# A change to a kernel

A Trainium2 kernel in raw Bass for eight cores. Each change is traced through the code before it is run; then its result is given, and at the end why.

## The inputs

From the reference program:

~~~python
kernel_name = 'mk_hybrid_d1_jaxref_r8_25d5ce'
~~~

The reference program's inputs, by name, type and shape, before any split over the cores:

~~~text
L0_attn_a_x: float32 [2, 1024, 128]
L0_attn_a_w_qkv: float32 [8, 16, 48]
L0_attn_a_w_proj: float32 [8, 16, 16]
L0_attn_a_b_proj: float32 [128]
L0_attn_b_ln1_g: float32 [128]
L0_attn_b_ln1_b: float32 [128]
L0_attn_b_w_qkv: float32 [128, 384]
L0_attn_b_b_qkv: float32 [384]
L0_attn_b_w_out: float32 [128, 128]
L0_attn_b_b_out: float32 [128]
L0_attn_b_ln2_g: float32 [128]
L0_attn_b_ln2_b: float32 [128]
L0_attn_b_w1: float32 [128, 512]
L0_attn_b_b1: float32 [512]
L0_attn_b_w2: float32 [512, 128]
L0_attn_b_b2: float32 [128]
L0_ffn_router_w: float32 [8, 128]
L0_ffn_w1: float32 [8, 512, 128]
L0_ffn_b1: float32 [8, 512]
L0_ffn_w2: float32 [8, 128, 512]
L0_ffn_b2: float32 [8, 128]
~~~

## The kernel

This version passes the check below. Parts that the changes do not touch are left out, as marked.

~~~python
from contextlib import ExitStack
import numpy as np
import concourse.bass as bass
from concourse import mybir
F32 = mybir.dt.float32
F32R = mybir.dt.float32r
BF16 = mybir.dt.bfloat16
ALU = mybir.AluOpType
ACT = mybir.ActivationFunctionType
AX = mybir.AxisListType.X
P = 128
B, N, CORES = 2, 1024, 8
OWN = B * N // CORES
BK = 64
TQ = OWN + BK
NT = N // P
H, D = 16, 8
SCALE = float(D) ** -0.5
EPS = 1e-5
PAIRS, QUADS = H // 2, H // 4
E, FF = 8, 512
LATE_EXPERTS = 2
FC = FF // P
WINDOWS = OWN // BK
K_PARTS = (0, 0, 0, 1, 1, 2)
Q_PARTS = (0, 1, 2, 0, 1, 0)
NR = len(K_PARTS)
PAIR_ROWS = 2 * D
STACK = NR * PAIR_ROWS
MAX_PARTS = 2
MAXROWS = slice(STACK, STACK + MAX_PARTS)
OWN_AT = BK
COLS0 = ((0, OWN_AT, P), (1, OWN_AT + P, P), (2, 0, BK))
# ... lines 34 to 40 stand in the diff
LN1G, LN1B, LN2G, LN2B, BQ, BKC, B1C = 0, 1, 2, 3, 4, 5, 6
STEPS = NT
ON_CHIP = 4
THROUGH_DRAM = ((ON_CHIP, PAIRS),)
STACKS_IN = 16 * 6
MAX_AT = ((1, 4, 7, 11, 14), (2, 4, 8, 12, 14))
TURN_AT = (12, 11)
VALUES_AT = ((0, 5, 8, 12), (3, 6, 10, 11))
NORM_AT = 15
AHEAD_OF = ((1, 3), (1, 4), (2, 0), (2, 1), (2, 2))
FIRST_PAIR = {2: [("max", 1, 2)], 3: [("v", 0)], 4: [("max", 1, 3)], 6: [("max", 1, 4)], 8: [("v", 1)],
# ... lines 52 to 74 left out
AHEAD = [("max", 0, 0), ("max", 0, 1), ("all_k", 1), ("all_q",), ("less_k", 1, 0), ("less_k", 1, 1), ("max", 0, 2),
         ("less_q", 1), ("less_k", 2, 0), ("less_k", 2, 1), ("max", 0, 3), ("less_q", 2), ("max", 0, 4),
         ("stack",), ("turn", 0), ("max", 1, 0), ("max", 1, 1)]
MAIN = AHEAD + [x for p in range(PAIRS) for i in range(2 * STEPS) for x in extras(p, i)]
SLOTTED = [x for x in MAIN if x[0] in ("max", "turn", "norm", "kstack", "qstack")]
# ... lines 80 to 83 left out
def offsets(sizes):
    at, found = 0, {}
    for name, n in sizes.items():
        found[name] = (at, at + n)
        at += n
    return found, at
def build(nc, dram, out):
    with ExitStack() as ctx:
        def sb(name, shape, dt=F32, stack=ctx):
            return stack.enter_context(nc.sbuf_tensor(name, shape, dt))
        sems = {}
        def S(name):
            if name not in sems:
                sems[name] = ctx.enter_context(nc.semaphore(name))
            return sems[name]
        def packed(name, sizes, dt):
            found, total = offsets(sizes)
            whole = sb(name, [P, total], dt)
            return whole, {k: whole[:, a:b] for k, (a, b) in found.items()}
        first, c1 = packed("first", FIRST, F32)
        later, c2 = packed("later", LATER, F32)
        halves, c3 = packed("halves", HALVES, BF16)
        second, c4 = packed("second", SECOND, F32)
        selects, c5 = packed("selects", SELECTS, BF16)
# ... lines 108 to 114 stand in the diff
        identb, less = c3["identb"], c3["less"]
        lessk, lessq = (c3[k].rearrange("p (s m) -> p s m", s=2) for k in ("lessk", "lessq"))
        selk, selq = (c3[k].rearrange("p (s m) -> p s m", s=3) for k in ("selk", "selq"))
        SELK, SELQ = ({1: first_sel} | {p: c5[f"{name}{p}"].rearrange("p (s m) -> p s m", s=3) for p in range(2, ON_CHIP)}
                      for name, first_sel in (("selk", selk), ("selq", selq)))
        causal = c3["causal"]
        tri = c3["tri"].rearrange("p (a b) -> p a b", a=E)
        b2 = sb("b2", [E, P])
        X = sb("X", [P, NT, P])
        XN = sb("XN", [P, NT, P])
        HN = sb("HN", [P, 3, P])
        rs = sb("rs", [P, 3, H])
# ... lines 127 to 133 left out
        hbk = sb("hbk", [P, 1])
        hbv = sb("hbv", [P, P])
        warmth = sb("warmth", [P, 512], BF16)
        XT = sb("XT", [P, N])
# ... lines 138 to 140 left out
        with ExitStack() as one:
            KA = sb("KA", [P, PAIRS, N], BF16, one)
            QZ = sb("QZ", [P, PAIRS, 2, TQ], BF16, one)
            QH = sb("QH", [P, PAIRS, 2, BK], BF16, one)
            Vs = sb("Vs", [P, NT, H, D + 1], F32, one)
# ... lines 146 to 156 left out
        with ExitStack() as two:
            XH = sb("XH", [P, TQ], F32R, two)
            XL = sb("XL", [P, TQ], F32R, two)
            CB = sb("CB", [P, E, TQ], F32, two)
            L = sb("L", [P, 3, E], F32, two)
            beats = sb("beats", [P, 3, E, E], BF16, two)
            ties = sb("ties", [P, 3, E, E], BF16, two)
            rank = sb("rank", [P, 3, E], F32, two)
            lmax = sb("lmax", [P, 3], F32, two)
            apart = sb("apart", [P, 3], F32, two)
            ratios = sb("ratios", [P, 3], F32, two)
            comb = sb("comb", [P, 3, E], F32, two)
            cres = sb("cres", [P, 3, E], F32, two)
            combT = sb("combT", [E, TQ], F32, two)
            yw = [sb(f"yw{j}", [P, TQ], F32, two) for j in range(2)]
            acc = sb("acc", [P, TQ], F32, two)
            with ExitStack() as hidden:
# ... lines 174 to 183 stand in the diff
            OTb = sb("OTb", [P, 2, QUADS, P], F32, two)
            Gb = sb("Gb", [P, FC, OWN], F32, two)
        ps = ctx.enter_context(nc.psum_tensor("ps", [P, 8, 512], F32))
        SB, OB, MB = (0, 1, 2), 3, (4, 6)
        LAST = (6, 5, 7)
        BACK = (0, 6, 3)
        UB, YB, CBB, TB = (0, 1, 2, 3), (4, 5, 6, 7), 6, 7
        REST = slice(ON_CHIP * PAIR_ROWS, P)
        kst = nc.dram_tensor("kst", (3, PAIR_ROWS, PAIRS - ON_CHIP, N), BF16, kind="Internal").ap()
        qst = nc.dram_tensor("qst", (3, PAIR_ROWS, PAIRS - ON_CHIP, 2 * TQ), BF16, kind="Internal").ap()
        block = ctx.enter_context(nc.Block())
        LATE_TURNS = 2 * WINDOWS - 2
        WITH_HALO, ALONE = ((0, P), (1, P), (2, BK)), ((0, P), (1, P))
        NORM_TILES = dict(na=tuple((t, P) for t in range(NT)), n0=WITH_HALO, nb=WITH_HALO,
# ... lines 198 to 209 left out
        def norm_apply(ve, tag, x, dst, i, rstd_count):
            t, n = NORM_TILES[tag][i]
            ve.wait_ge(S("norm_rstd"), rstd_count)
            nc.vector.tensor_scalar(dst[0:n, t, :], x[0:n, t, :], mv[0:n, t, 0:1], rstd[0:n, t:t + 1],
                                    ALU.subtract, ALU.mult).then_inc(S(f"{tag}_normed"), 1)
        def of_x(t, n):
            return X[0:n, t, :]
        SUMS = dict(n0=(2, 4, 1), nb=(0, 1, 2), nb2=(0, 1), n1=(4, 5))
        def sums(tag):
            return lambda t, n: ps[0:n, SUMS[tag][t], 0:P]
        def put_residual(tag, src, t, n):
            nc.tensor.matmul(sums(tag)(t, n), ident[0:n, 0:n], src[0:n, t, :], start=True, stop=False, skip_group_check=True)
# ... lines 222 to 225 left out
        RSTD_AT = dict(na=0, n0=2, nb=3, nb2=5, n1=6)
# ... lines 227 to 237 left out
        def norm_guard(ve, lo, hi, moments, to, scale, eps):
            ve.wait_ge(S("norm_moments"), moments)
            nc.vector.tensor_scalar(to[:, lo:hi], mv[:, lo:hi, 1], scale, eps, ALU.mult, ALU.add).then_inc(S("norm_guarded"), 1)
# ... lines 241 to 243 left out
        def keep_warm(n, bank=5):
            for _ in range(n):
                nc.tensor.matmul(ps[:, bank, :], warmth[:, 0:P], warmth[:, :], start=True, stop=True)
        def turn(pe, src, cols, bank, normed):
            for i, (t, at, n) in enumerate(cols):
                pe.wait_ge(S(normed), i + 1)
                last = nc.tensor.transpose(ps[:, bank, at:at + n], src[0:n, t, :], ident[0:n, 0:n])
# ... lines 251 to 261 left out
        class Mixture:
            def __init__(self, m, number, cols, residual, normed, warm):
                self.m, self.r, self.cols, self.residual, self.normed, self.warm = m, number, cols, residual, normed, warm
                self.n = sum(n for _, _, n in cols)
# ... lines 266 to 270 left out
            def tensor(self, pe):
                n, e0 = self.n, self.e0
                def up(e):
                    for f in range(FC):
                        w = slice(f * P, (f + 1) * P)
                        if e:
                            pe.wait_ge(S("gelu_out"), FC * (e0 + e - 1) + f + 1)
# ... lines 278 to 283 left out
                        if (e, f) == COMBINE_AT:
                            pe.wait_ge(self.sem("weights"), 1)
                            for t, at, k in self.cols:
                                last = nc.tensor.transpose(ps[0:E, TB, at:at + k], comb[0:k, t, :], ident[0:k, 0:k])
                            last.then_inc(self.sem("combT_full"), 1)
                def down(e):
# ... lines 290 to 294 left out
                    def product(f, a, g, k):
                        return nc.tensor.matmul(y, a[:, e, 1, f * P:(f + 1) * P], g[e % 2][:, f, 0:n],
                                                start=(f == 0 and k == 0), stop=(f == FC - 1 and k == 2))
# ... lines 298 to 316 left out
                pe.wait_ge(S(self.residual), len(self.cols))
                for t, at, k in self.cols:
                    last = nc.tensor.transpose(ps[:, YB[0], at:at + k], X[0:k, t, :], ident[0:k, 0:k])
                last.then_inc(S("residual_turned"), 1)
                keep_warm(*self.warm)
                for i, (t, at, k) in enumerate(self.cols):
                    pe.wait_ge(S(self.normed), i + 1)
                    for bank in (CBB, TB):
                        last = nc.tensor.transpose(ps[:, bank, at:at + k], XN[0:k, t, :], ident[0:k, 0:k])
# ... lines 326 to 328 left out
                for t, at, k in self.cols:
                    last = nc.tensor.matmul(ps[0:k, CBB, t * E:(t + 1) * E], XT[:, at:at + k], rw, start=True, stop=True)
# ... lines 331 to 342 left out
                pe.wait_ge(S("gelu_out"), FC * (e0 + E))
                pe.wait_ge(self.sem("acc"), E - 1)
                for t, at, k in self.cols:
                    nc.tensor.matmul(sums("nb")(t, k), acc[:, at:at + k], ident, start=True, stop=False, skip_group_check=True)
                pe.wait_ge(S("y_weighed"), e0 + E)
                for t, at, k in self.cols:
                    nc.tensor.matmul(sums("nb")(t, k), yw[(E - 1) % 2][:, at:at + k], ident, start=False, stop=True,
                                     skip_group_check=True).then_inc(self.sem("y_turned"), 1)
            def scalar(self, act):
# ... lines 352 to 356 left out
                def gelu(e, f):
                    act.wait_ge(S("up_done"), FC * (e0 + e) + f + 1)
                    if e >= 2 and f == 0:
                        act.wait_ge(S("g_low"), 2 * (e0 + e) - 2)
                    nc.scalar.activation(G[e % 2][:, f, 0:n], ps[:, UB[f], 0:n], ACT.Gelu,
                                         bias=b1e[:, e, f:f + 1]).then_inc(S("gelu_out"), 1)
                def high(e, half):
                    f = 2 * half
                    act.wait_ge(S("gelu_out"), FC * (e0 + e) + f + 2)
# ... lines 366 to 369 left out
                for e in range(E):
                    for f in range(FC):
# ... lines 372 to 378 left out
            def vector(self, ve):
                n, e0 = self.n, self.e0
                ve.wait_ge(self.sem("turned"), 1)
                nc.vector.tensor_copy(XT[:, 0:n], ps[:, CBB, 0:n]).then_inc(self.sem("xt"), 1)
                ve.wait_ge(self.sem("xt"), 1)
                ve.wait_ge(self.sem("xh"), 1)
                nc.vector.tensor_tensor(XL[:, 0:n], XT[:, 0:n], XH[:, 0:n], ALU.subtract).then_inc(self.sem("xl"), 1)
                def high(e):
                    if e >= 2:
                        ve.wait_ge(S("down_done"), e0 + e - 1)
                    ve.wait_ge(S("gelu_out"), FC * (e0 + e) + 2)
                    nc.vector.tensor_copy(GH[e % 2][:, 0:2, 0:n], G[e % 2][:, 0:2, 0:n]).then_inc(S("g_high_first"), 1)
                def low(e, half):
                    f = slice(2 * half, 2 * half + 2)
# ... lines 393 to 402 left out
                def weigh(e):
# ... lines 404 to 407 left out
                    nc.vector.tensor_tensor(yw[e % 2][:, 0:n], ps[:, YB[e % len(YB)], 0:n], CB[:, e, 0:n], ALU.mult)\
# ... lines 409 to 412 left out
                for e in range(2, E):
# ... lines 414 to 418 left out
                    if e == 2:
                        ve.wait_ge(self.sem("bias_full"), 1)
                        ve.wait_ge(self.sem("xh"), 1)
                        nc.vector.tensor_tensor(acc[:, 0:n], acc[:, 0:n], ps[:, CBB, 0:n], ALU.add).then_inc(self.sem("acc0"), 1)
# ... lines 423 to 427 left out
            def route(self, ve, first_half, second_half):
# ... lines 429 to 434 left out
                nt = len(self.cols)
                ve.wait_ge(S("l_clear"), 1)
                ve.wait_ge(self.sem("logits"), 1)
                for t, _, k in self.cols:
# ... lines 439 to 441 left out
                mine = l.unsqueeze(3).broadcast_to([P, nt, E, E])
                theirs = l.unsqueeze(2).broadcast_to([P, nt, E, E])
                ve.wait_ge(done, filled)
                tied = step(nc.vector.tensor_tensor(tie, theirs, mine, ALU.is_equal))
                highest = step(nc.vector.tensor_reduce(lmax[:, 0:nt], l, AX, ALU.max))
                beaten = step(nc.vector.tensor_tensor(beat, theirs, mine, ALU.is_gt))
                ve.wait_ge(done, tied)
                lower = step(nc.vector.tensor_tensor(tie, tie, tri.unsqueeze(1).broadcast_to([P, nt, E, E]), ALU.mult))
                ve.wait_ge(done, highest)
                step(nc.vector.tensor_tensor(cres[:, 0:nt, :], l,
                                             lmax[:, 0:nt].unsqueeze(2).broadcast_to([P, nt, E]), ALU.subtract))
                ve.wait_ge(done, lower)
                beaten = step(nc.vector.tensor_tensor(beat, beat, tie, ALU.add))
                first_half[0]()
                ve.wait_ge(done, beaten)
                ranked = step(nc.vector.tensor_reduce(rank[:, 0:nt, :], beat, AX, ALU.add))
# ... lines 458 to 460 left out
                chosen = step(nc.vector.scalar_tensor_tensor(c, r, 1.0, cres[:, 0:nt, :], ALU.is_equal, ALU.mult))
                ve.wait_ge(done, chosen)
                apart_at = step(nc.vector.tensor_reduce(apart[:, 0:nt], c, AX, ALU.add))
# ... lines 464 to 467 left out
                total = step(nc.vector.tensor_scalar(lmax[:, 0:nt], ratio, 1.0, None, ALU.add))
                second = step(nc.vector.scalar_tensor_tensor(c, r, 1.0, ratio.unsqueeze(2).broadcast_to([P, nt, E]),
                                                             ALU.is_equal, ALU.mult))
# ... lines 471 to 473 left out
                both = step(nc.vector.scalar_tensor_tensor(c, r, 0.0, c, ALU.is_equal, ALU.add))
                ve.wait_ge(done, inverse)
                ve.wait_ge(done, both)
                nc.vector.tensor_tensor(c, c, lmax[:, 0:nt].unsqueeze(2).broadcast_to([P, nt, E]), ALU.mult)\
                  .then_inc(self.sem("weights"), 1)
            def sync(self, sp):
# ... lines 480 to 483 left out
                sp.dma_start(CB[:, :, 0:self.n], combs.unsqueeze(0).broadcast_to([P, E, self.n])).then_inc(self.sem("cb_in"), 16)
            def gpsimd(self, g):
                n, nt = self.n, len(self.cols)
# ... lines 487 to 490 left out
                for e in range(E - 1):
# ... lines 492 to 494 left out
                    nc.gpsimd.tensor_tensor(acc[:, 0:n], acc[:, 0:n], yw[e % 2][:, 0:n], ALU.add).then_inc(self.sem("acc"), 1)
# ... lines 496 to 498 left out
        def _(sp):
# ... lines 500 to 516 left out
            for a, b in THROUGH_DRAM:
                row = 0
                for part, groups in ((0, 3), (1, 2), (2, 1)):
                    rows = PAIR_ROWS * groups
                    sp.dma_start(KA[row:row + rows, a:b, :].rearrange("r a t -> r (a t)"),
                                 kst[part, :, a - ON_CHIP:b - ON_CHIP, :].rearrange("q a t -> q (a t)").unsqueeze(0)
                                 .broadcast_to([groups, PAIR_ROWS, (b - a) * N])).then_inc(S(f"stacks_in{a}"), 16)
# ... lines 524 to 545 left out
        def _(g):
            nc.gpsimd.memset(mhalf[:, :], -0.5).then_inc(S("consts_set"), 1)
            nc.gpsimd.memset(euler[:, :], float(np.e)).then_inc(S("consts_set"), 1)
# ... lines 549 to 551 left out
            nc.gpsimd.memset(Vs[:, :, :, D:D + 1], 1.0).then_inc(S("vs_set"), 1)
            def split_weights(e):
                g.wait_ge(S(f"w_in{e % 2}"), 16 * (e // 2 + 1))
                for i in range(4):
                    c = (slice(None), i // 2, slice(256 * (i % 2), 256 * (i % 2) + 256))
# ... lines 557 to 561 left out
            g.wait_ge(S("vs_set"), 1)
            nc.gpsimd.tensor_tensor(hbk[:, :], colb[:, BKC:BKC + 1], hm[:, 0:1], ALU.mult).then_inc(S("hbk_set"), 1)
            nc.gpsimd.tensor_scalar(hbv[:, :], bvb, hm[:, 1:2], None, ALU.mult).then_inc(S("hbv_set"), 1)
            for t, n in ((0, P), (1, P), (2, BK)):
                nc.gpsimd.tensor_tensor(X[0:n, t, :], X[0:n, t, :], bpa[0:n, :], ALU.add).then_inc(S("x_biased"), 1)
            for e in range(E - LATE_EXPERTS):
                split_weights(e)
            norm_power(g, 0, 3, RSTD_AT["n0"] + 1, rstd)
            nc.gpsimd.memset(L[:, :, :], 0.0).then_inc(S("l_clear"), 1)
            mix0.gpsimd(g)
# ... lines 572 to 585 stand in the diff
                v = Vb[:, w0:w1, :, 0:D]
                nc.gpsimd.tensor_tensor(v, v, bias.rearrange("p (h d) -> p h d", h=H).unsqueeze(1)
                                        .broadcast_to([P, w1 - w0, H, D]), ALU.add).then_inc(S("vb_out"), 1)
            g.wait_ge(S("m0_x"), 2)
            g.wait_ge(S("norm_rstd"), RSTD_AT["nb"] + 2)
            for t, n in ALONE:
                nc.gpsimd.tensor_scalar(XN[0:n, t, :], X[0:n, t, :], mv[0:n, t, 0:1], rstd[0:n, t:t + 1],
                                        ALU.subtract, ALU.mult).then_inc(S("nb_normed"), 1)
            g.wait_ge(S("nb_normed"), 2)
            nc.gpsimd.tensor_tensor(XN[:, 0:2, :], XN[:, 0:2, :], bob.unsqueeze(1).broadcast_to([P, 2, P]),
                                    ALU.add).then_inc(S("xn_biased"), 1)
            norm_power(g, 0, 2, RSTD_AT["nb2"] + 1, rstd)
            g.wait_ge(S("nb2_normed"), 2)
            nc.gpsimd.tensor_tensor(XN[:, 0:2, :], XN[:, 0:2, :], b2b.unsqueeze(1).broadcast_to([P, 2, P]),
                                    ALU.add).then_inc(S("xn_biased"), 1)
            g.wait_ge(S("xn_biased"), 2)
            nc.gpsimd.tensor_tensor(X[:, 0:2, :], X[:, 0:2, :], XN[:, 0:2, :], ALU.add).then_inc(S("x_plus"), 1)
# ... lines 603 to 605 left out
        def _(act):
            act.wait_ge(S("first_in"), 16)
            nc.scalar.activation(wq0, wq0, ACT.Copy, scale=SCALE).then_inc(S("wq0_scaled"), 1)
            act.wait_ge(S("second_in"), 16)
            nc.scalar.activation(wq, wq, ACT.Copy, scale=SCALE).then_inc(S("wq_scaled"), 1)
            act.wait_ge(S("na_turned"), 1)
            nc.scalar.activation(XT[:, 0:512], ps[:, 0, :], ACT.Copy).then_inc(S("xt_first"), 1)
            for stage in range(3):
                for i in range(2):
                    c = slice(512 * i, 512 * i + 512)
# ... lines 616 to 640 left out
            def v_out(i):
                act.wait_ge(S("vs_set"), 1)
                act.wait_ge(S("a_v"), i + 1)
                nc.scalar.activation(Vs[:, 4 * i:4 * i + 4, :, 0:D].rearrange("p m h d -> p (m h) d"),
                                     ps[:, OB, :].rearrange("p (m d) -> p m d", d=D), ACT.Copy).then_inc(S("v_out"), 1)
            def turned(p):
# ... lines 647 to 650 left out
                nc.scalar.activation(QZ[MAXROWS, p, :, 0:BK],
# ... lines 652 to 679 left out
            for t, at, n in COLS0:
                act.wait_ge(S("pv_done"), STEPS * QUADS)
                nc.scalar.activation(OT[:, QUADS - 1, at:at + n], ps[:, OB, at:at + n], ACT.Copy).then_inc(S("o_out"), 1)
            for t, at, n in COLS0:
                act.wait_ge(S("o_back"), t + 1)
                nc.scalar.activation(XT[:, at:at + n], ps[:, BACK[t], 0:n], ACT.Copy).then_inc(S("o_xt"), 1)
            nc.scalar.activation(warm[:, :], mhalf[:, 0:1], ACT.Gelu)
            copy_sums(act, "n0", X, "x1")
            mix0.scalar(act)
            nc.scalar.activation(warm[:, :], mhalf[:, 0:1], ACT.Exp)
            copy_sums(act, "nb", X, "m0_x")
            act.wait_ge(S("b_turned"), 1)
            nc.scalar.activation(XT[:, 0:TQ], ps[:, TB, 0:TQ], ACT.Identity, bias=colb[:, LN1B:LN1B + 1],
# ... lines 693 to 704 stand in the diff
            def b_pt(u):
                act.wait_ge(S("b_pturned"), u + 1)
                if u >= 4:
                    act.wait_ge(S("b_pv"), u - 3)
                nc.scalar.activation(PT[u % 4][:, :, :], ps[:, 4 + u % 2, :].rearrange("p (a n) -> p a n", a=4),
                                     ACT.Copy).then_inc(S("b_pt"), 1)
            def b_xt(t):
                act.wait_ge(S("ob_back"), t + 1)
                nc.scalar.activation(XT[:, t * P:(t + 1) * P], ps[:, 2 + t, 0:P], ACT.Copy).then_inc(S("ob_xt"), 1)
            def b_out(u):
                act.wait_ge(S("b_pv"), u + 1)
                w, i = u // 2, u % 2
                at = BK * (w % 2)
                nc.scalar.activation(OTb[:, w // 2, 2 * i:2 * i + 2, at:at + BK],
                                     ps[:, 6 + i, 0:2 * BK].rearrange("p (q n) -> p q n", q=2),
# ... lines 720 to 723 left out
            for w0, w1, scale in ((0, 1, hm[:, 1:2]), (1, WINDOWS, 1.0)):
                nc.scalar.activation(Vb[:, w0:w1, :, 0:D].rearrange("p w h d -> p (w h) d"),
                                     ps[:, 6, w0 * P:w1 * P].rearrange("p (m d) -> p m d", d=D), ACT.Copy,
                                     scale=scale).then_inc(S("vb_scaled"), 1)
            b_exp(1)
            for u in range(2 * WINDOWS):
                if u < LATE_TURNS:
                    b_pt(u)
                if u + 2 < 2 * WINDOWS:
# ... lines 733 to 735 left out
            b_out(2 * WINDOWS - 1)
# ... lines 737 to 741 left out
            nc.scalar.activation(XT[:, 0:OWN], ps[:, TB, 0:OWN], ACT.Identity, bias=colb[:, LN2B:LN2B + 1],
                                 scale=colb[:, LN2G:LN2G + 1]).then_inc(S("b2_xt"), 1)
            for f in range(FC):
                act.wait_ge(S("mlp_up"), f + 1)
                nc.scalar.activation(Gb[:, f, :], ps[:, f, 0:OWN], ACT.Gelu, bias=colb[:, B1C + f:B1C + f + 1])\
# ... lines 747 to 753 left out
        def _(ve):
# ... lines 755 to 769 left out
            nc.vector.tensor_copy(XT[:, 512:1024], ps[:, 1, :]).then_inc(S("xt_second"), 1)
# ... lines 771 to 775 left out
            def gather_halo(a, b):
                nc.vector.tensor_copy(QH[0:STACK, a:b, :, :], QZ[0:STACK, a:b, :, 0:BK]).then_inc(S("qh_out"), 1)
# ... lines 778 to 789 left out
            def head_norm(q, bank):
                ve.wait_ge(S("o_turned"), q + 1)
                for t0, t1, n in ((0, 2, P), (2, 3, BK)):
                    o = ps[0:n, bank, t0 * P:t1 * P].rearrange("p (t h c) -> p t h c", t=t1 - t0, h=4)
                    r = rs[0:n, t0:t1, 4 * q:4 * q + 4]
                    nc.vector.reciprocal(r, o[:, :, :, D]).then_inc(S("rs_ready"), 1)
                for i, (t0, t1, n) in enumerate(((0, 2, P), (2, 3, BK))):
# ... lines 797 to 799 left out
                    nc.vector.tensor_tensor(
                        HN[0:n, t0:t1, 32 * q:32 * q + 32].rearrange("p t (h d) -> p t h d", h=4), o[:, :, :, 0:D],
                        r.unsqueeze(3).broadcast_to([n, t1 - t0, 4, D]), ALU.mult).then_inc(S("o_normed"), 1)
            seen = 0
            for item in SLOTTED:
                bank = MB[slot_of(item)]
                if item[0] == "max":
# ... lines 807 to 818 left out
                    nc.vector.tensor_reduce(mx[:, p % 2, c:c + 1], ps[:, bank:bank + 2, :].rearrange("p a n -> p (a n)"),
                                            AX, ALU.max, negate=True).then_inc(S("max_done"), 1)
# ... lines 821 to 833 left out
            for t, _, n in COLS0:
                ve.wait_ge(S("o_turned"), QUADS + t)
                nc.vector.reciprocal(rs[0:n, t, 4 * QUADS - 4:4 * QUADS],
                                     ps[0:n, LAST[t], 0:P].rearrange("p (h c) -> p h c", h=4)[:, :, D]).then_inc(S("rs_ready"), 1)
            for t, _, n in COLS0:
                ve.wait_ge(S("rs_ready"), 2 * QUADS - 1 + t)
                nc.vector.tensor_tensor(
                    HN[0:n, t, P - 32:P].rearrange("p (h d) -> p h d", h=4),
                    ps[0:n, LAST[t], 0:P].rearrange("p (h c) -> p h c", h=4)[:, :, 0:D],
                    rs[0:n, t, 4 * QUADS - 4:4 * QUADS].unsqueeze(2).broadcast_to([n, 4, D]), ALU.mult).then_inc(S("o_normed"), 1)
            norm_vector(ve, "n0", X, XN, "a_projected", "x1")
            mix0.vector(ve)
            for i in range(3):
                ve.wait_ge(S("m0_y_turned"), i + 1)
                norm_moments(ve, "nb", sums("nb"), i)
            for i in range(3):
                norm_aggregate(ve, "nb", i)
            norm_guard(ve, 0, 3, norm_at["nb"] + 3, rstd2, 1.0 + EPS, EPS * EPS)
            norm_guard(ve, 0, 3, norm_at["nb"] + 3, rstd, 1.0, EPS)
            ve.wait_ge(S("norm_rstd"), RSTD_AT["nb"] + 1)
            for t, n in WITH_HALO:
                ve.wait_ge(S("m0_x"), t + 1)
# ... lines 856 to 868 stand in the diff
            def b_shift(u):
                ve.wait_ge(S("b_max"), u + 1)
                if u >= 4:
                    ve.wait_ge(S("b_pturned"), u - 3)
# ... lines 873 to 881 stand in the diff
                nc.vector.reciprocal(rs[:, t, :], o[:, :, D]).then_inc(S("b_inverse"), 1)
                ve.wait_ge(S("b_inverse"), t + 1)
                nc.vector.tensor_tensor(HN[:, t, :].rearrange("p (h d) -> p h d", h=H), o[:, :, 0:D],
                                        rs[:, t, :].unsqueeze(2).broadcast_to([P, H, D]), ALU.mult).then_inc(S("ob_normed"), 1)
            def b_pt(u):
                ve.wait_ge(S("b_pturned"), u + 1)
                ve.wait_ge(S("b_pv"), u - 3)
                nc.vector.tensor_copy(PT[u % 4][:, :, :], ps[:, 4 + u % 2, :].rearrange("p (a n) -> p a n", a=4))\
                  .then_inc(S("b_pt_late"), 1)
            for u in range(2 * WINDOWS):
                b_max(u)
                b_shift(u)
            for t, u in enumerate(range(LATE_TURNS, 2 * WINDOWS)):
# ... lines 895 to 900 left out
        def _(pe):
# ... lines 902 to 908 left out
            halo_and_rest = ps[:, 0:2, :].rearrange("p b n -> p (b n)")[:, 0:2 * TQ].rearrange("p (a n) -> p a n", a=2)[:, :, 0:BK]
            nc.tensor.transpose(halo_and_rest, XN[:, 2, :], ident)
            nc.tensor.transpose(ps[:, 0, TQ + BK:512], XN[:, 3, :], ident).then_inc(S("na_turned"), 1)
# ... lines 912 to 915 left out
            def first_of_k(i):
                pe.wait_ge(S(("xt_first", "xt_second")[i]), 1)
                nc.tensor.matmul(ps[0:STACK, 2 + i, :], wk0, XT[:, 512 * i:512 * i + 512], start=True, stop=True)\
                  .then_inc(S("k0_ready"), 1)
            def first_of_q(j):
                pe.wait_ge(S("wq0_scaled"), 1)
                nc.tensor.matmul(ps[0:STACK, 4 + j, 0:TQ], wq0[:, j, :], XT[:, 0:TQ], start=True, stop=True).then_inc(S("q0_ready"), 1)
            def less_k0(stage, i):
                pe.wait_ge(S("k0_copied"), 2 * (stage - 1) + i + 1)
                nc.tensor.matmul(ps[0:STACK, 2 + i, :], lessk[0:STACK, stage - 1, :],
                                 first_k[0:STACK, stage - 1, 512 * i:512 * i + 512],
                                 start=False, stop=True, skip_group_check=True).then_inc(S("k0_ready"), 1)
            def less_q0(stage, j):
                pe.wait_ge(S("q0_copied"), 2 * (stage - 1) + j + 1)
                nc.tensor.matmul(ps[0:STACK, 4 + j, 0:TQ], lessq[0:STACK, stage - 1, :], first_q[0:STACK, stage - 1, j, :],
                                 start=False, stop=True, skip_group_check=True).then_inc(S("q0_ready"), 1)
# ... lines 932 to 944 left out
            def do_all_k(i):
                nc.tensor.matmul(ps[:, i, :], wk, XT[:, 512 * i:512 * i + 512], start=True, stop=True).then_inc(S("k_ready"), 1)
            def do_all_q():
                pe.wait_ge(S("wq_scaled"), 1)
                pe.wait_ge(S("k0_copied"), 6)
                for j in range(2):
                    last = nc.tensor.matmul(ps[:, 2 + j, 0:TQ], wq[:, j * P:(j + 1) * P], XT[:, 0:TQ], start=True, stop=True)
                last.then_inc(S("q_ready"), 1)
            def do_less_k(stage, i):
                pe.wait_ge(S(f"k_copied{i}"), stage)
                nc.tensor.matmul(ps[:, i, :], less, partk[:, stage - 1, 512 * i:512 * i + 512],
                                 start=False, stop=True, skip_group_check=True).then_inc(S("k_ready"), 1)
            def do_less_q(stage):
                pe.wait_ge(S("q_copied"), stage)
                for j in range(2):
                    last = nc.tensor.matmul(ps[:, 2 + j, 0:TQ], less, partq[:, stage - 1, j, :],
                                            start=False, stop=True, skip_group_check=True)
# ... lines 962 to 975 left out
            def do_v(i):
                if i:
                    pe.wait_ge(S("v_out"), 1)
                for t in range(4):
                    m = 4 * i + t
                    last = nc.tensor.matmul(ps[:, OB, t * P:(t + 1) * P], XT[:, m * P:(m + 1) * P], wv, start=True, stop=True)
                last.then_inc(S("a_v"), 1)
            do_all_k(0)
            def slot_free(item):
                at = SLOTTED.index(item)
                if at < 2:
                    return
                before = SLOTTED[at - 2]
# ... lines 989 to 998 left out
            def do_max(p, c):
# ... lines 1000 to 1010 left out
                if c < 4:
                    at = OWN_AT + P * (c % 2)
                    q = QZ[0:STACK, p, c // 2, at:at + P]
# ... lines 1014 to 1020 left out
            def do_turn(p):
# ... lines 1022 to 1024 left out
                for c in range(5):
                    o = ps[MAXROWS, bank, c * P:(c + 1) * P] if c < 4 else ps[MAXROWS, bank + 1, 0:P]
                    last = nc.tensor.matmul(o, mparts[:, p % 2, c, :], identb, start=True, stop=True)
                last.then_inc(S("turned"), 1)
            def do_norm(q):
# ... lines 1030 to 1032 left out
                for t, at, n in COLS0:
                    last = nc.tensor.transpose(ps[0:n, bank, t * P:(t + 1) * P], OT[:, q, at:at + n], ident)
                last.then_inc(S("o_turned"), 1)
            def do_pv(q, k):
# ... lines 1037 to 1041 left out
                for h in range(4):
                    last = nc.tensor.matmul(ps[32 * h:32 * h + D + 1, OB, 0:TQ], Vs[:, k, 4 * q + h, :],
# ... lines 1044 to 1063 left out
            DO = dict(kstack=do_kstack, qstack=do_qstack, max=do_max, turn=do_turn, norm=do_norm, pv=do_pv, less_k=do_less_k, less_q=do_less_q,
                      stack=do_stack, v=do_v, all_k=do_all_k, all_q=do_all_q)
# ... lines 1066 to 1086 left out
            for i, (t, at, n) in enumerate(COLS0):
                pe.wait_ge(S("o_out"), QUADS + i)
                nc.tensor.transpose(ps[0:n, LAST[t], 0:P], OT[:, QUADS - 1, at:at + n], ident).then_inc(S("o_turned"), 1)
            put_residual("n0", X, *WITH_HALO[-1])
            for t, at, n in COLS0:
                pe.wait_ge(S("o_normed"), 2 * QUADS - 1 + t)
                nc.tensor.transpose(ps[:, BACK[t], 0:n], HN[0:n, t, :], ident[0:n, 0:n]).then_inc(S("o_back"), 1)
            keep_warm(1)
            pe.wait_ge(S("later_in"), 16)
            for t, at, n in COLS0:
                pe.wait_ge(S("o_xt"), t + 1)
                nc.tensor.matmul(sums("n0")(t, n), XT[:, at:at + n], wpa, start=False, stop=True, skip_group_check=True)\
                  .then_inc(S("a_projected"), 1)
            keep_warm(4)
            pe.wait_ge(S("small_in"), 16)
            mix0.tensor(pe)
            keep_warm(10, 3)
# ... lines 1104 to 1113 stand in the diff
                                            start=True, stop=True)
# ... lines 1115 to 1134 stand in the diff
                if u >= 2:
                    pe.wait_ge(S("b_pt"), u - 1)
                for a in range(4):
                    last = nc.tensor.transpose(ps[:, 4 + u % 2, a * P:(a + 1) * P], PB[u % 4][:, a, :], ident)
                last.then_inc(S("b_pturned"), 1)
            def b_values(u):
                w, i = u // 2, u % 2
                if u < LATE_TURNS:
                    pe.wait_ge(S("b_pt"), u + 1)
                else:
                    pe.wait_ge(S("b_pt_late"), u - LATE_TURNS + 1)
                if u == 0:
                    pe.wait_ge(S("vb_out"), 2)
# ... lines 1148 to 1159 stand in the diff
                    last = nc.tensor.transpose(ps[:, t, q * P:(q + 1) * P], OTb[:, t, q, :], ident)
                last.then_inc(S("ob_turned"), 1)
            def b_back(t):
                pe.wait_ge(S("ob_normed"), t + 1)
                nc.tensor.transpose(ps[:, 2 + t, 0:P], HN[:, t, :], ident).then_inc(S("ob_back"), 1)
                if t == 0:
                    pe.wait_ge(S("xn_biased"), 1)
                put_residual("nb2", XN, t, P)
            def b_project(t):
                pe.wait_ge(S("ob_xt"), t + 1)
                nc.tensor.matmul(sums("nb2")(t, P), XT[:, t * P:(t + 1) * P], wob, start=False, stop=True, skip_group_check=True)\
                  .then_inc(S("b_projected"), 1)
            for u in range(4):
                b_scores(u)
                if u == 1:
                    b_all_values()
            for u in range(2 * WINDOWS):
                b_turn(u)
                if u + 4 < 2 * WINDOWS:
                    b_scores(u + 4)
                if u == LATE_TURNS:
                    b_heads(0)
                if u:
                    b_values(u - 1)
            b_back(0)
            b_values(2 * WINDOWS - 1)
            b_heads(1)
            b_project(0)
            b_back(1)
            b_project(1)
            keep_warm(9, 6)
            turn(pe, HN, COLS1, TB, "nb2_normed").then_inc(S("b2_turned"), 1)
            keep_warm(3, 6)
            pe.wait_ge(S("b2_xt"), 1)
            for f in range(FC):
                nc.tensor.matmul(ps[:, f, 0:OWN], w1b[:, f * P:(f + 1) * P], XT[:, 0:OWN], start=True, stop=True).then_inc(S("mlp_up"), 1)
# ... lines 1196 to 1198 left out
            for f in range(FC):
                pe.wait_ge(S("mlp_gelu"), f + 1)
                for t in range(2):
                    ins = nc.tensor.matmul(sums("n1")(t, P), Gb[:, f, t * P:(t + 1) * P], w2b[:, f, :],
                                           start=False, stop=(f == FC - 1), skip_group_check=True)
                    if f == FC - 1:
# ... lines 1205 to 1207 left out
def kernel(**inputs):
# ... lines 1209 to 1211 left out
    a = {k: np.ascontiguousarray(v) for k, v in inputs.items()}
    f32, bf16 = np.float32, ml_dtypes.bfloat16
    def blockdiag(w):
        g, ci, co = w.shape
        full = np.zeros((g * ci, g * co), f32)
# ... lines 1217 to 1219 left out
    def rows(v):
        return np.broadcast_to(v, (P, v.shape[0]))
    def selector(parts, pair=1):
        full = np.zeros((P, 3, STACK), f32)
        for r, part in enumerate(parts):
            for i in range(PAIR_ROWS):
                full[PAIR_ROWS * pair + i, part, PAIR_ROWS * r + i] = 1
        return full.reshape(P, -1)
    def taking_off(parts):
        full = np.zeros((P, 2, STACK), f32)
        for r, part in enumerate(parts):
            for i in range(PAIR_ROWS * r, PAIR_ROWS * (r + 1)):
                full[i, :part, i] = -1
        return full.reshape(P, -1)
    wqkv = blockdiag(a["L0_attn_a_w_qkv"])
# ... lines 1235 to 1243 stand in the diff
    bq = a["L0_attn_b_b_qkv"]
    cols = [a["L0_attn_b_ln1_g"], a["L0_attn_b_ln1_b"], a["L0_attn_b_ln2_g"], a["L0_attn_b_ln2_b"],
            bq[0:P], bq[P:2 * P]] + [a["L0_attn_b_b1"][f * P:(f + 1) * P] for f in range(FC)]
    cols += [np.zeros(P, f32)] * (12 - len(cols))
    def pack(sizes, parts, dt):
        for name, n in sizes.items():
            assert parts[name].shape == (P, n), (name, parts[name].shape)
        return np.ascontiguousarray(np.concatenate([parts[k] for k in sizes], axis=1).astype(dt) if dt is bf16
                                    else np.concatenate([parts[k] for k in sizes], axis=1))
# ... lines 1253 to 1261 stand in the diff
                                  wq0=np.tile(wq[:, :, 0].reshape(P, 2, PAIR_ROWS), (1, 1, NR)).reshape(P, 2 * STACK)), f32),
        "second": pack(SECOND, dict(wq=wq.reshape(P, 2 * P), wk=wqkv[:, P:2 * P], wv=wqkv[:, 2 * P:]), f32),
        "halves": pack(HALVES, dict(identb=np.eye(P, dtype=f32), less=-np.eye(P, dtype=f32),
                                    lessk=taking_off(K_PARTS), lessq=taking_off(Q_PARTS),
                                    selk=selector(K_PARTS), selq=selector(Q_PARTS),
                                    causal=causal, tri=rows(np.tril(np.ones((E, E), f32), -1).reshape(-1))), bf16),
        "selects": pack(SELECTS, {f"{name}{p}": selector(parts, p) for p in range(2, ON_CHIP)
                                  for name, parts in (("selk", K_PARTS), ("selq", Q_PARTS))}, bf16),
        "b2": a["L0_ffn_b2"],
        "ones": np.ones((MAX_PARTS, PAIRS * N), bf16),
        "ffn_w": np.ascontiguousarray(np.stack(
            [a["L0_ffn_w1"].transpose(0, 2, 1),
             a["L0_ffn_w2"].reshape(E, P, FC, P).transpose(0, 3, 2, 1).reshape(E, P, FF)], axis=2)),
# ... lines 1275 to 1277 left out
    for c in range(CORES):
        row, start = c // (CORES // B), OWN * (c % (CORES // B))
        order = np.roll(np.arange(N), BK - start)
        order = np.concatenate([order[BK:TQ], order[0:BK], order[TQ:]])
        hm = np.ones((P, 2), f32)
        if start == 0:
            hm[:, 0] = 0
            hm[0:BK, 1] = 0
        in_maps.append({f"in_{k}": v for k, v in shared.items()}
                       | {"in_x": np.ascontiguousarray(x[row, order]), "in_later": pack(LATER, later | {"hm": hm}, f32)})
# ... lines 1288 to 1290 left out
    out = nc.dram_tensor("out", (OWN, P), F32, kind="ExternalOutput").ap()
    build(nc, dram, out)
    r = run_bass_kernel_spmd(nc, in_maps, core_ids=list(range(CORES)))
    return np.concatenate([r.results[c]["out"] for c in range(CORES)]).reshape(B, N, P)
~~~

## The check

Each version is built for the chip and then run in the instruction-level simulator with its race detector on. The run must end, and the outputs must be finite and agree with the reference within bounds. A version can fail by a data race, a semaphore race, a deadlock, NaN or inf, wrong values, a read of memory that it has not written, or a refusal by the build. The simulator fills memory that was never written with NaN and refuses most reads of bytes that still belong to an earlier tile.

## Change 1, to the kernel above

~~~diff
--- before.py
+++ after.py
@@ -34,7 +34,7 @@
 COLS1 = ((0, 0, P), (1, P, P))
 FIRST = dict(ident=P, wk0=STACK, wq0=2 * STACK)
 SECOND = dict(wq=2 * P, wk=P, wv=P)
-LATER = dict(wpa=P, bpa=P, rw=E, b1e=E * FC, colb=12, maskh=H, hm=2,
+LATER = dict(wpa=P, bpa=P, rw=E, b1e=E * FC, colb=12, mask4=4, hm=2,
              wqkvb=3 * P, bvb=P, bob=P, b2b=P, wob=P, w1b=FF, w2b=FC * P)
 HALVES = dict(identb=P, less=P, lessk=2 * STACK, lessq=2 * STACK, selk=3 * STACK, selq=3 * STACK, causal=P, tri=E * E)
 SELECTS = dict(selk2=3 * STACK, selq2=3 * STACK, selk3=3 * STACK, selq3=3 * STACK)
@@ -108,7 +108,7 @@
         ident, wk0 = c1["ident"], c1["wk0"]
         wq0 = c1["wq0"].rearrange("p (j m) -> p j m", j=2)
         wq, wk, wv = (c4[k] for k in SECOND)
-        wpa, bpa, rw, colb, maskh, hm = (c2[k] for k in ("wpa", "bpa", "rw", "colb", "maskh", "hm"))
+        wpa, bpa, rw, colb, mask4, hm = (c2[k] for k in ("wpa", "bpa", "rw", "colb", "mask4", "hm"))
         wqkvb, bvb, bob, b2b, wob, w1b = (c2[k] for k in ("wqkvb", "bvb", "bob", "b2b", "wob", "w1b"))
         w2b = c2["w2b"].rearrange("p (f c) -> p f c", c=P)
         b1e = c2["b1e"].rearrange("p (e f) -> p e f", f=FC)
@@ -174,10 +174,9 @@
                 G = [sb(f"G{j}", [P, FC, TQ], F32, hidden) for j in range(2)]
                 GH = [sb(f"GH{j}", [P, FC, TQ], F32R, hidden) for j in range(2)]
                 GL = [sb(f"GL{j}", [P, FC, TQ], F32R, hidden) for j in range(2)]
-            QF = sb("QF", [P, OWN], F32, two)
-            QM = sb("QM", [P, WINDOWS, H, BK], F32, two)
+            QM = sb("QM", [P, WINDOWS, 4, BK], F32, two)
             KT = sb("KT", [P, TQ], F32, two)
-            Vb = sb("Vb", [P, WINDOWS, H, 32], F32, two)
+            Vb = sb("Vb", [P, WINDOWS, H, D + 1], F32, two)
             PB = [sb(f"PB{j}", [P, 4, P], F32, two) for j in range(4)]
             PT = [sb(f"PT{j}", [P, 4, P], F32, two) for j in range(4)]
             mxb = sb("mxb", [P, 4, PAIRS // 2], F32, two)
@@ -572,14 +571,7 @@
             norm_power(g, 0, 3, RSTD_AT["nb"] + 1, rstd2)
             norm_power(g, 0, 3, RSTD_AT["nb"] + 2, rstd)
             g.wait_ge(S("later_in"), 16)
-            nc.gpsimd.memset(Vb[:, :, :, :], 0.0).then_inc(S("vb_zero"), 1)
-            g.wait_ge(S("vb_zero"), 1)
             nc.gpsimd.memset(Vb[:, :, :, D:D + 1], 1.0).then_inc(S("vb_set"), 1)
-            g.wait_ge(S("bq_out"), 1)
-            for w, h in ((1, slice(8, H)), (2, slice(0, H)), (3, slice(0, H))):
-                nh = h.stop - h.start
-                nc.gpsimd.tensor_tensor(QM[:, w, h, :], QF[:, w * BK:(w + 1) * BK].unsqueeze(1).broadcast_to([P, nh, BK]),
-                                        maskh[:, h].unsqueeze(2).broadcast_to([P, nh, BK]), ALU.mult).then_inc(S("qm_late"), 1)
             g.wait_ge(S("hbv_set"), 1)
             g.wait_ge(S("vb_scaled"), 2)
             for w0, w1, bias in ((0, 1, hbv), (1, WINDOWS, bvb)):
@@ -693,12 +685,8 @@
                                  scale=colb[:, LN1G:LN1G + 1]).then_inc(S("b_xt"), 1)
             act.wait_ge(S("b_k"), 1)
             act.wait_ge(S("hbk_set"), 1)
-            nc.scalar.activation(KT[:, 0:BK], ps[:, 1, 0:BK], ACT.Identity, bias=hbk[:, 0:1], scale=hm[:, 0:1]).then_inc(S("bk_out"), 1)
-            nc.scalar.activation(KT[:, BK:P], ps[:, 1, BK:P], ACT.Identity, bias=colb[:, BKC:BKC + 1]).then_inc(S("bk_out"), 1)
-            act.wait_ge(S("b_k"), 2)
-            nc.scalar.activation(KT[:, P:TQ], ps[:, 4, P:TQ], ACT.Identity, bias=colb[:, BKC:BKC + 1]).then_inc(S("bk_out"), 1)
-            act.wait_ge(S("b_q"), 2)
-            nc.scalar.activation(QF[:, :], ps[:, 5, 0:OWN], ACT.Identity, bias=colb[:, BQ:BQ + 1]).then_inc(S("bq_out"), 1)
+            nc.scalar.activation(KT[:, 0:BK], ps[:, 4, 0:BK], ACT.Identity, bias=hbk[:, 0:1], scale=hm[:, 0:1]).then_inc(S("bk_out"), 1)
+            nc.scalar.activation(KT[:, BK:TQ], ps[:, 4, BK:TQ], ACT.Identity, bias=colb[:, BKC:BKC + 1]).then_inc(S("bk_out"), 1)
             def b_exp(u):
                 act.wait_ge(S("b_shifted"), u + 1)
                 nc.scalar.activation(PB[u % 4][:, :, :], PB[u % 4][:, :, :], ACT.Exp).then_inc(S("b_exp"), 1)
@@ -856,13 +844,12 @@
                 nc.vector.tensor_scalar(HN[0:n, t, :], X[0:n, t, :], mv[0:n, t, 0:1], rstd2[0:n, t:t + 1],
                                         ALU.subtract, ALU.mult).then_inc(S("nb1_normed"), 1)
             ve.wait_ge(S("b_q"), 1)
-            def spread(w, i):
-                h = slice(8 * i, 8 * i + 8)
-                q = ps[:, 3, w * BK:(w + 1) * BK].unsqueeze(1).broadcast_to([P, 8, BK])
-                nc.vector.scalar_tensor_tensor(QM[:, w, h, :], q, colb[:, BQ:BQ + 1], maskh[:, h].unsqueeze(2).broadcast_to([P, 8, BK]),
-                                               ALU.add, ALU.mult).then_inc(S("qm_early"), 1)
+            def spread(w):
+                q = ps[:, 5, w * BK:(w + 1) * BK].unsqueeze(1).broadcast_to([P, 4, BK])
+                nc.vector.scalar_tensor_tensor(QM[:, w, :, :], q, colb[:, BQ:BQ + 1], mask4.unsqueeze(2).broadcast_to([P, 4, BK]),
+                                               ALU.add, ALU.mult).then_inc(S("qm_out"), 1)
             def scores_of(u):
-                return ps[:, u % 4, :].rearrange("p (a n) -> p a n", n=P)
+                return ps[:, 0:4, (u % 4) * P:(u % 4 + 1) * P]
             def b_max(u):
                 ve.wait_ge(S("b_scored"), u + 1)
                 nc.vector.tensor_reduce(mxb[:, u % 4, :], scores_of(u), AX, ALU.max).then_inc(S("b_max"), 1)
@@ -873,9 +860,8 @@
                 nc.vector.tensor_tensor(PB[u % 4][:, :, :], scores_of(u),
                                         mxb[:, u % 4, :].unsqueeze(2).broadcast_to([P, 4, P]),
                                         ALU.subtract).then_inc(S("b_shifted"), 1)
-            spread(0, 0)
-            spread(0, 1)
-            spread(1, 0)
+            for w in range(WINDOWS):
+                spread(w)
             def b_norm(t):
                 ve.wait_ge(S("ob_turned"), t + 1)
                 o = ps[:, t, :].rearrange("p (h c) -> p h c", h=H)
@@ -1104,10 +1090,8 @@
             turn(pe, HN, COLS0, TB, "nb1_normed").then_inc(S("b_turned"), 1)
             keep_warm(3, 3)
             pe.wait_ge(S("b_xt"), 1)
-            nc.tensor.matmul(ps[:, 1, 0:P], wqkvb[:, P:2 * P], XT[:, 0:P], start=True, stop=True).then_inc(S("b_k"), 1)
-            nc.tensor.matmul(ps[:, 3, 0:OWN], wqkvb[:, 0:P], XT[:, BK:TQ], start=True, stop=True).then_inc(S("b_q"), 1)
-            nc.tensor.matmul(ps[:, 4, P:TQ], wqkvb[:, P:2 * P], XT[:, P:TQ], start=True, stop=True).then_inc(S("b_k"), 1)
             nc.tensor.matmul(ps[:, 5, 0:OWN], wqkvb[:, 0:P], XT[:, BK:TQ], start=True, stop=True).then_inc(S("b_q"), 1)
+            nc.tensor.matmul(ps[:, 4, 0:TQ], wqkvb[:, P:2 * P], XT[:, 0:TQ], start=True, stop=True).then_inc(S("b_k"), 1)
             def b_all_values():
                 for w in range(WINDOWS):
                     last = nc.tensor.matmul(ps[:, 6, w * P:(w + 1) * P], XT[:, w * BK:w * BK + P], wqkvb[:, 2 * P:3 * P],
@@ -1115,20 +1099,18 @@
                 last.then_inc(S("b_v"), 1)
             def b_scores(u):
                 w, i = u // 2, u % 2
-                if u % 2 == 0 and w < 2:
-                    pe.wait_ge(S("bk_out"), 2 + w)
-                if u < 3:
-                    pe.wait_ge(S("qm_early"), u + 1)
-                else:
-                    pe.wait_ge(S("qm_late"), w)
+                at = (u % 4) * P
                 if u >= 4:
                     pe.wait_ge(S("b_shifted"), u - 3)
-                nc.tensor.matmul(ps[:, u % 4, :].rearrange("p (a n) -> p a n", a=4)[:, :, BK:P], identb,
-                                 causal[:, BK:P].unsqueeze(1).broadcast_to([P, 4, BK]), start=True, stop=False, skip_group_check=True)
                 for a in range(4):
-                    h = 2 * (4 * i + a)
-                    last = nc.tensor.matmul(ps[:, u % 4, a * P:(a + 1) * P], QM[:, w, h:h + 2, :].rearrange("p j n -> p (j n)"),
-                                            KT[:, w * BK:w * BK + P], start=False, stop=(a == 3), skip_group_check=True)
+                    nc.tensor.matmul(ps[:, a, at + BK:at + P], identb, causal[:, BK:P], start=True, stop=False, skip_group_check=True)
+                if u == 0:
+                    pe.wait_ge(S("bk_out"), 2)
+                pe.wait_ge(S("qm_out"), w + 1)
+                for a in range(4):
+                    r = slice(32 * a, 32 * a + 32)
+                    last = nc.tensor.matmul(ps[:, a, at:at + P], QM[r, w, 2 * i:2 * i + 2, :].rearrange("p j n -> p (j n)"),
+                                            KT[r, w * BK:w * BK + P], start=False, stop=True, skip_group_check=True)
                 last.then_inc(S("b_scored"), 1)
             def b_turn(u):
                 pe.wait_ge(S("b_exp"), u + 1)
@@ -1148,12 +1130,13 @@
                 if u >= 2:
                     pe.wait_ge(S("ob_out"), u - 1)
                 for g in range(8):
-                    last = nc.tensor.matmul(ps[32 * (g % 4):32 * (g % 4) + 32, 6 + i, (g // 4) * BK:(g // 4 + 1) * BK],
-                                            Vb[:, w, 8 * i + g, :], PT[u % 4][:, g // 2, (g % 2) * BK:(g % 2 + 1) * BK],
+                    h = 4 * (g // 2) + 2 * i + g % 2
+                    last = nc.tensor.matmul(ps[32 * (g % 4):32 * (g % 4) + D + 1, 6 + i, (g // 4) * BK:(g // 4 + 1) * BK],
+                                            Vb[:, w, h, :], PT[u % 4][:, g // 2, (g % 2) * BK:(g % 2 + 1) * BK],
                                             start=True, stop=True, skip_group_check=True)
                 last.then_inc(S("b_pv"), 1)
             def b_heads(t):
-                pe.wait_ge(S("b_shifted"), 5 + t)
+                pe.wait_ge(S("b_shifted"), 2 * WINDOWS)
                 for q in range(QUADS):
                     if q % 2 == 0:
                         pe.wait_ge(S("ob_out"), 4 * t + 3 + q // 2)
@@ -1235,9 +1218,11 @@
     wq = np.zeros((P, 2, H // 2, 2, D), f32)
     for j in range(2):
         wq[:, j, :, j] = wqkv[:, 0:P].reshape(P, H // 2, 2, D)[:, :, j]
-    maskh = np.zeros((P, H), f32)
-    for h in range(H):
-        maskh[h * D:(h + 1) * D, h] = SCALE
+    mask4 = np.zeros((P, 4), f32)
+    for s in range(4):
+        for g in range(4):
+            mask4[32 * g + s * D:32 * g + (s + 1) * D, s] = SCALE
+    by_unit = np.concatenate([np.arange(h * D, (h + 1) * D) for i in range(2) for g in range(4) for h in (4 * g + 2 * i, 4 * g + 2 * i + 1)])
     causal = np.zeros((P, P), f32)
     for i in range(P):
         causal[i, BK + i % BK + 1:] = -1e30
@@ -1253,9 +1238,9 @@
     later = dict(wpa=blockdiag(a["L0_attn_a_w_proj"]), bpa=rows(a["L0_attn_a_b_proj"]),
                  rw=a["L0_ffn_router_w"].T,
                  b1e=a["L0_ffn_b1"].reshape(E, FC, P).transpose(2, 0, 1).reshape(P, E * FC),
-                 colb=np.stack(cols, axis=1), maskh=maskh, wqkvb=a["L0_attn_b_w_qkv"],
+                 colb=np.stack(cols, axis=1), mask4=mask4, wqkvb=a["L0_attn_b_w_qkv"],
                  bvb=rows(bq[2 * P:3 * P]), bob=rows(a["L0_attn_b_b_out"]), b2b=rows(a["L0_attn_b_b2"]),
-                 wob=a["L0_attn_b_w_out"], w1b=a["L0_attn_b_w1"],
+                 wob=a["L0_attn_b_w_out"][by_unit], w1b=a["L0_attn_b_w1"],
                  w2b=a["L0_attn_b_w2"].reshape(FC, P, P).transpose(1, 0, 2).reshape(P, FC * P))
     shared = {
         "first": pack(FIRST, dict(ident=np.eye(P, dtype=f32), wk0=np.tile(wqkv[:, P:P + PAIR_ROWS], (1, NR)),
~~~

### Trace

1. The hunks, in order.
 - LATER and its unpacking: `maskh` [P,16] becomes `mask4` [P,4].
 - Buffers: `QF` goes, `QM` becomes [P,4,4,64], and `Vb`'s last dimension goes from 32 to 9.
 - GpSimd: the zero memset, the `vb_zero` wait, the `bq_out` wait and the `qm_late` products go.
 - ScalarE: `KT` comes from bank 4 only, in two pieces.
 - VectorE: `spread(w)` reads bank 5 and increments `qm_out`; `scores_of(u)` becomes columns (u%4)*128 of banks 0 to 3; four spreads replace three.
 - PE projections: q to bank 5, k to bank 4.
 - PE `b_scores`: mask and scores go to banks 0 to 3, with 32-row operands.
 - PE `b_values`: 9 output rows and new head order; `b_heads` waits for `b_shifted` 8.
 - Host: `mask4`, `by_unit`, `wob[by_unit]`.

2. Host and shapes. Partition 32g+8s+d belongs to head 4g+s, and `mask4` puts SCALE there in column s. Packing asserts (P,4), which `np.zeros((P, 4))` meets. `colb` remains 12 wide. No name `maskh` is left in the printed lines.

3. Head order. In unit (w,i), bank a takes `QM[r, w, 2*i:2*i+2, :]` with r = 32a..32a+31, giving heads 4a+2i and 4a+2i+1. In `b_values`, g=0, i=0 gives h=0; g=5, i=1 gives 8+2+1=11, and `PT[u % 4][:, 2, 64:128]` is bank 2, j=1, head 11. The output slot order is i*8+g, and `by_unit` lists i, then the group, then the two heads: the same order. `wob` rows match.

4. Are the 32-row operands legal? Both start at 0, 32, 64 or 96, so the row tile agrees with the start partitions. The Trainium skill's PSUM page says two TensorE writes from different row tiles into one bank collide. Row tile a writes only `ps[:, a, ...]`, so the four tiles of a unit go to four banks. No such collision arises among them.

5. Accumulation bits. `start=True` on the mask clears the bits of the whole of bank a, other units' columns included. Are any of those groups still open? Each `b_scores(u)` issues mask and score for all four banks before the next call, and matmuls complete in program order, so every other column group is finished and keeps its data. Columns at..at+63 then have clear bits and are overwritten; at+64..at+127 are added to the mask. The values are right.

6. The mask matmuls for u=0 now precede `pe.wait_ge(S("bk_out"), 2)`. Who last read banks 0 to 2? ScalarE's `copy_sums(act, "nb", ...)` comes before the `b_xt` activation in its queue, and PE has waited on `b_xt`. VectorE's moments lead to `nb1_normed`, on which `turn` waits. Those readers are ordered.

7. `Vb` without the zero memset, and 9 output rows. `b_out` still reads all 128 partitions of `ps[:, 6 + i, 0:2 * BK]`; rows 9 to 31 of each quadrant are not written by `b_values`. Bank 6 holds the value projection over all partitions and 512 columns; bank 7 (TB) holds the transposed rows in columns 0 to 319. Both are finite, and `b_norm` takes only channels 0 to 8. No NaN and no unwritten read comes from there. In `Vb`, ScalarE writes channels 0 to 7 and the memset writes channel 8, so every byte is written. Whether ScalarE waits on `vb_set` stands in left-out lines 720 to 723; channel 8 and channels 0:D are disjoint anyway, and PE's `vb_out` follows the memset on GpSimd's queue with a ScalarE handshake between.

8. Space and aliasing. QM, KT, Vb, PB start where the closed `hidden` stack held G, GH and GL. All three sizes shrink, so no overflow. VectorE, GpSimd and ScalarE reach them after `m0_y_turned`, `norm_rstd` or `b_turned`, all downstream of the last down-projection. That closes.

9. Removed waits. `qm_early`, `qm_late`, `bq_out`, `b_q` 2 and `b_k` 2 lose producer and waiter together. `b_q` reaches 1, `b_k` reaches 1, `bk_out` 2, `qm_out` 4; `b_scores(6)` asks for 4. `b_heads(0)`, issued at u=6, asks for `b_shifted` 8: `b_scores(7)` was issued at u=3, and `b_shift(7)` needs `b_pturned` 4, already issued. No cycle.

10. Banks 4 and 5. `b_turn(0)` writes bank 4 after `bk_out` 2. `b_turn(1)` writes bank 5 after `b_exp` 2, hence after `b_shift(1)`, which follows all four spreads in VectorE's strict FIFO. Ordered.

11. Banks 0 to 3 between PE and VectorE. In the old layout unit u had bank u%4 to itself. Now every unit touches all four. Can PE write one unit while VectorE reads another? First trips: `b_scores(0)` increments `b_scored` to 1. `b_scores(1)` waits only on `qm_out` 1, and `b_scores(2)` and `b_scores(3)` on `qm_out` 2, that is `spread(1)`. VectorE goes through `spread(3)` and then `b_max(0)`, whose only wait is `b_scored` 1. Nothing makes `b_max(0)` follow `b_scores(1)` to `b_scores(3)`; only speed would.

12. Middle trip, u=4, called after `b_turn(0)`. Its gate is `pe.wait_ge(S("b_shifted"), u - 3)`, value 1. PE then writes the mask and scores into columns 0..127 of banks 0 to 3. On `b_shifted` 1, VectorE moves on to `b_max(1)`, with `b_scored` 2 already met, reading `ps[:, 0:4, 128:256]`: the same four banks, all partitions. `b_shift(1)` follows with the same read. `b_turn(0)` needs `b_exp` 1 first, which only shifts PE along VectorE's run of units 1 to 3; no semaphore holds either side. Last trip: `b_scores(7)` waits `b_shifted` 4 while VectorE may read units 4 to 6, again banks 0 to 3.

13. Do disjoint columns save it? The byte ranges are disjoint, so the values would be right if banks were free. But the PSUM page says any two engines on one bank and quadrant at once raise `PSUM_COLLISION`, disjoint columns included, and that guards must be by bank, not by address. Only `b_shifted` for unit u-4 guards this, which leaves units u-3 to u-1 unguarded.

14. Weighing. Arithmetic, head order, space, written bytes and waits all close. The remaining fault is the PE write against the VectorE read in banks 0 to 3, first possible at `b_scores(1)` against `b_max(0)` and unordered again at `b_scores(4)` against `b_max(1)`. The forecast is a data race by PSUM bank conflict; the doubt is whether the detector reports a conflict on disjoint columns.

Verdict before the run: it fails with a data race (chance of passing: 27 in 100).

### Result

The version failed with a data race.

~~~text
PsumBankConflict: PSUM bank conflict (core 0): DVE READ(ps) and the earlier PE WRITE(ps) both use PSUM bank 0, partitions 0-31, and nothing orders them: the earlier instruction is PE instruction #748 and engine DVE is only synchronized with PE instructions through #735.
Prior Instruction I-2764 :  PE Matmult out=[dt.float32@ps_set+320:[[4096, 128], [1, 64]]] in=[dt.bfloat16@halves_set+1280:[[1408, 128], [1, 64]], dt.bfloat16@halves_set:[[1408, 128], [1, 128]]] start_tensor_calc=True stop_tensor_calc=False tile_size=(128, 128) tile_position=(0, 0) 
Current Instruction I-1411 : DVE TensorReduce wait:S[b_scored]>=1 out=[dt.float32@mxb_set:[[16, 128], [1, 4]]] in=[dt.float32@ps_set:[[4096, 128], [512, 4], [1, 128]]] op=AluOpType.max axis=AxisListType.X  update:S[b_max]++1
~~~

## Trying a fix

Steps 11 and 13 found this. PE #748 is `b_scores(2)`'s mask, bank 0 from column 320; `b_max(0)` waits only for `b_scored` 1, ordering PE through #735. Every unit now writes all four banks, so each needs every earlier unit's `b_shifted`; separate banks per unit would clash across row tiles.

~~~diff
--- before.py
+++ after.py
@@ -1101,6 +1101,6 @@
                 w, i = u // 2, u % 2
                 at = (u % 4) * P
-                if u >= 4:
-                    pe.wait_ge(S("b_shifted"), u - 3)
+                if u:
+                    pe.wait_ge(S("b_shifted"), u)
                 for a in range(4):
                     nc.tensor.matmul(ps[:, a, at + BK:at + P], identb, causal[:, BK:P], start=True, stop=False, skip_group_check=True)
~~~

`b_shift(u-1)` is VectorE's last read of unit u-1, so PE enters banks 0 to 3 only when they are idle, and `b_scored` covers the other direction. The new risk is a cycle: `b_scores(7)` asks for `b_shifted` 7, whose `b_shift(6)` needs `b_pturned` 3, while `b_turn(3)` is already issued. `b_scores(1)` needs only `b_shift(0)`. No count changes. A hidden fault in the 9-row value products or the reused buffers remains possible. Chance of passing: 84 in 100.

The patched version passed the check.

The run confirms that waiting for every earlier unit's `b_shifted` removes the report; it was not run on a chip. The patch cures the fault. It gives up scoring a unit while VectorE still reads an earlier one.

Corrections: "would clash" holds for one bank per unit with four row tiles, not for every separation. "needs only `b_shift(0)`": `b_scores(1)` also waits `qm_out` 1. "No count changes": increments stay, awaited values change.

## Why change 1 failed

The deciding rule is in both the message and the Trainium skill's PSUM page: guard by bank × quadrant, not by address. In the kernel before the change unit u had bank `u % 4` alone, and `b_shifted` u-3 freed it. The change kept that wait while every unit came to write all four banks. On a chip, overlapping accesses raise the collision error and the read mostly returns wrong data, by the same page.

The trace in hindsight. Steps 11 to 13 decided it: the right banks, the missing wait and the bank rule. Step 11 names `b_scores(1)` to `b_scores(3)` against `b_max(0)`; the reported pair lies within that. False: step 8, "All three sizes shrink", said of QM, KT, Vb and PB: only QM (16 to 4 slots) and Vb (32 to 9) shrink, KT and PB are unchanged and QF is gone; the conclusion that space suffices stands. The first result settles step 14's doubt: the detector does report disjoint columns of one bank. The failing run stopped before step 12's race at `b_scores(4)`; in the patched version the new wait orders that place too. Step 7 left the `vb_set` wait to left-out lines and rested on disjoint channels.

To carry over. When a change of PSUM layout spreads each work unit over banks that neighbouring units also use, recheck every PE wait against all units still being read in those banks, since disjoint columns give no protection.
